# A change to a kernel

A Trainium2 kernel in Tile for eight cores. Each change is traced through the code before it is run; then its result is given, and at the end why.

## The inputs

From the reference program:

~~~python
kernel_name = 'mk_recurrent_d2_jaxref_r8_a46f0c'
~~~

The reference program's inputs, by name, type and shape, before any split over the cores:

~~~text
L0_attn_hidden_states: bfloat16 [8, 512, 256]
L0_attn_Wq: bfloat16 [256, 2048]
L0_attn_Wk: bfloat16 [256, 1024]
L0_attn_Wv: bfloat16 [256, 1024]
L0_attn_Wg: bfloat16 [256, 8]
L0_attn_Wc: bfloat16 [2048, 256]
L0_attn_bc: bfloat16 [256]
L0_ffn_Wr: bfloat16 [32, 256]
L0_ffn_br: bfloat16 [32]
L0_ffn_W1: bfloat16 [32, 128, 256]
L0_ffn_W2: bfloat16 [32, 256, 128]
L0_ffn_Ws1: bfloat16 [256, 256]
L0_ffn_Ws2: bfloat16 [256, 256]
L1_attn_Wu: bfloat16 [256, 256]
L1_attn_bu: bfloat16 [256]
L1_attn_Wv: bfloat16 [256, 256]
L1_attn_bv: bfloat16 [256]
L1_attn_Wg1: bfloat16 [64, 256]
L1_attn_bg1: bfloat16 [64]
L1_attn_Wg2: bfloat16 [256, 64]
L1_attn_bg2: bfloat16 [256]
L1_attn_conv_w: bfloat16 [256, 1, 3]
L1_attn_conv_b: bfloat16 [256]
L1_ffn_w_router: bfloat16 [256, 16]
L1_ffn_we1: bfloat16 [16, 256, 128]
L1_ffn_we3: bfloat16 [16, 256, 128]
L1_ffn_we2: bfloat16 [16, 128, 256]
L1_ffn_ws1: bfloat16 [256, 512]
L1_ffn_ws3: bfloat16 [256, 512]
L1_ffn_ws2: bfloat16 [512, 256]
~~~

## The kernel

This version passes the check below.

~~~python
from concourse import mybir
import concourse.bass as bass
from concourse.masks import make_identity
BF = mybir.dt.bfloat16
F32 = mybir.dt.float32
AF = mybir.ActivationFunctionType
ALU = mybir.AluOpType
AX = mybir.AxisListType
PSUM = bass.MemoryType.PSUM
DRAM = bass.MemoryType.DRAM
def input_shard_spec():
    return {"L0_attn_hidden_states": (("core_a", "core_b", "hbm"), None, None)}
def kernel(tc, ins, outs):
    nc = tc.nc
    V, S, G, T = nc.vector, nc.scalar, nc.gpsimd, nc.tensor
    out = outs[0]
    flip = [0]
    def evac(dst, src):
        flip[0] ^= 1
        if flip[0]:
            V.tensor_copy(dst, src)
        else:
            S.activation(dst, src, AF.Copy)
    with (
        tc.tile_pool(name="w", bufs=1) as w,
        tc.tile_pool(name="wk", bufs=2) as wk,
        tc.tile_pool(name="dr", bufs=1, space=DRAM) as dr,
        tc.tile_pool(name="psA", bufs=2, space=PSUM) as psA,
        tc.tile_pool(name="psC", bufs=2, space=PSUM) as psC,
        tc.tile_pool(name="psD", bufs=2, space=PSUM) as psD,
    ):
        def A(name="A"):
            return psA.tile([128, 1024], F32, tag="A", name=name)
        def C(name="C"):
            return psC.tile([128, 512], F32, tag="C", name=name)
        def D(name="D"):
            return psD.tile([128, 512], F32, tag="D", name=name)
        def Cb(name="Cb"):
            return psC.tile([128, 1024], BF, tag="C", name=name)
        def W(shape, dt, name, tag=None):
            return w.tile(shape, dt, name=name, tag=tag or name)
        def load(name, shape, ap, tag=None):
            t = W(shape, BF, name, tag)
            nc.sync.dma_start(out=t[:], in_=ap)
            return t
        def load_T(name, src, rows, cols):
            t = W([128, cols // 128, rows], BF, name)
            nc.sync.dma_start_transpose(out=t[:], in_=src[:, :])
            return t
        x_in = ins["L0_attn_hidden_states"]
        xb = load("xb", [128, 4, 256], x_in.rearrange("o (a p) c -> p (o a) c", p=128))
        wg = load("wg", [128, 2, 8], ins["L0_attn_Wg"].rearrange("(k p) n -> p k n", p=128))
        wrT = load_T("wrT", ins["L0_ffn_Wr"], 32, 256)
        br = load("br", [1, 32], ins["L0_ffn_br"].rearrange("(o n) -> o n", o=1))
        wkv = W([128, 2, 2, 1024], BF, "wkv", "t_kv")
        wkk, wv = wkv[:, 0], wkv[:, 1]
        nc.sync.dma_start(out=wkk, in_=ins["L0_attn_Wk"].rearrange("(k p) n -> p k n", p=128))
        wq = load("wq", [128, 2, 2048], ins["L0_attn_Wq"].rearrange("(k p) n -> p k n", p=128), "t_q")
        nc.sync.dma_start(out=wv, in_=ins["L0_attn_Wv"].rearrange("(k p) n -> p k n", p=128))
        ident = W([128, 128], BF, "ident")
        make_identity(nc, ident[:])
        ones1 = W([1, 128], BF, "ones1")
        V.memset(ones1[:], 1.0)
        mhalf = W([128, 4], F32, "mhalf")
        V.memset(mhalf[:], -0.5)
        v = W([128, 4, 8, 129], BF, "v", "t_v")
        V.memset(v[:, :, :, 128:129], 1.0)
        offt = W([8, 1], F32, "offt")
        OFF = 6.906768
        V.memset(offt[:], OFF)
        identf = W([8, 8], F32, "identf")
        make_identity(nc, identf[:])
        def ln_half(src, a0, dst, nm, lo=None, tmp=None):
            st = W([128, 2, 6], F32, nm + "st")
            mv = W([128, 2, 2], F32, nm + "mv")
            rs = W([128, 2], F32, nm + "rs")
            for i in range(2):
                V.bn_stats(st[:, i, :], src[:, a0 + i, :])
            for i in range(2):
                V.bn_aggr(mv[:, i, :], st[:, i, :])
            V.tensor_scalar(rs[:], mv[:, :, 1], 1e-5, None, op0=ALU.add)
            G.tensor_tensor(rs[:], rs[:], mhalf[:, 0:2], op=ALU.pow)
            for i in range(2):
                V.tensor_scalar(dst[:, a0 + i, :], src[:, a0 + i, :], mv[:, i, 0:1], rs[:, i:i + 1],
                                op0=ALU.subtract, op1=ALU.mult)
            return mv, rs
        def tr_half(src, a0, dst, off):
            p = Cb("xTp")
            for k in range(2):
                for i in range(2):
                    T.transpose(p[:, k * 256 + i * 128:k * 256 + (i + 1) * 128],
                                src[:, a0 + i, k * 128:(k + 1) * 128], ident[:])
            evac(dst[:, :, off + a0 * 128:off + a0 * 128 + 256], p[:, 0:512].rearrange("p (k t) -> p k t", k=2))
        xn = W([128, 4, 256], BF, "xn", "t_xn")
        xT = W([128, 2, 512], BF, "xT0")
        stats = []
        for hf in range(2):
            stats.append(ln_half(xb, 2 * hf, xn, "n0%d" % hf))
            tr_half(xn, 2 * hf, xT, 0)
        gp = C("gp")
        for k in range(2):
            T.matmul(gp[0:8, :], wg[:, k, :], xT[:, k, :], start=k == 0, stop=k == 1)
        ga = W([8, 512], F32, "ga")
        gm = W([8, 512], F32, "gm")
        lg = W([8, 512], F32, "lg")
        S.activation(ga[:], gp[0:8, :], AF.Abs, bias=offt[:])
        V.tensor_scalar(gm[:], gp[0:8, :], OFF, 0.0, op0=ALU.add, op1=ALU.min)
        S.activation(ga[:], ga[:], AF.Exp, scale=-1.0)
        S.activation(ga[:], ga[:], AF.Ln, bias=1.0)
        V.tensor_tensor_scan(lg[:], gm[:], ga[:], 0.0, op0=ALU.add, op1=ALU.subtract)
        lgd = dr.tile([8, 512], F32, name="lgd")
        nc.sync.dma_start(out=lgd[:], in_=lg[:])
        def load_lgb(h):
            t = wk.tile([128, 4, 512], F32, name="lgb", tag="gb")
            nc.sync.dma_start(
                out=t[:].rearrange("p h t -> p (h t)"),
                in_=lgd[h:h + 4, :].rearrange("(o h) t -> o (h t)", o=1).to_broadcast([128, 2048]))
            return t
        kT = W([128, 8, 512], BF, "kT")
        qT = W([128, 16, 512], BF, "qT", "sh1")
        def proj(dst, wt, hp):
            p = A("pj")
            for i in range(2):
                for k in range(2):
                    T.matmul(p[:, i * 512:(i + 1) * 512], wt[:, k, (2 * hp + i) * 128:(2 * hp + i + 1) * 128],
                             xT[:, k, :], start=k == 0, stop=k == 1)
            evac(dst[:, 2 * hp:2 * hp + 2, :].rearrange("p a b -> p (a b)"), p[:])
        for hp in range(4):
            proj(kT, wkk, hp)
        ngp = C("ngp")
        for j in range(4):
            T.transpose(ngp[:, j * 8:(j + 1) * 8], lg[:, j * 128:(j + 1) * 128], identf[:])
        ng = W([128, 4, 8], F32, "ng")
        V.tensor_scalar(ng[:].rearrange("p a b -> p (a b)"), ngp[:, 0:32], -1.0, None, op0=ALU.mult)
        xnl = W([128, 4, 256], BF, "xnl", "t_xl")
        xn32 = W([128, 4, 256], F32, "xn32", "t_sl")
        xTl = W([128, 2, 512], BF, "xTl", "t_xTl")
        for hf in range(2):
            mv, rs = stats[hf]
            for i in range(2):
                V.tensor_scalar(xn32[:, 2 * hf + i, :], xb[:, 2 * hf + i, :], mv[:, i, 0:1], rs[:, i:i + 1],
                                op0=ALU.subtract, op1=ALU.mult)
            f = slice(2 * hf, 2 * hf + 2)
            V.tensor_tensor(xnl[:, f, :], xn32[:, f, :], xn[:, f, :], op=ALU.subtract)
            tr_half(xnl, 2 * hf, xTl, 0)
        rp = C("rp")
        for a in range(4):
            o = rp[:, a * 32:(a + 1) * 32]
            for k in range(2):
                T.matmul(o, xT[:, k, a * 128:(a + 1) * 128], wrT[:, k, :], start=k == 0, stop=False)
                T.matmul(o, xTl[:, k, a * 128:(a + 1) * 128], wrT[:, k, :], start=False, stop=False)
            T.matmul(o, ones1[:], br[:], start=False, stop=True)
        sg = W([128, 4, 8, 4], F32, "sg")
        sgf = sg[:].rearrange("p a g e -> p (a g e)")
        S.activation(sgf, rp[:, 0:128], AF.Exp, scale=-1.0)
        V.tensor_scalar(sgf, sgf, 1.0, None, op0=ALU.add)
        V.reciprocal(sgf, sgf)
        sg3 = sg[:].rearrange("p a g e -> p (a g) e")
        t4 = W([128, 8, 32], F32, "t4")
        a0, a1, a2, a3 = (sg3[:, :, i] for i in range(4))
        V.tensor_tensor(t4[:, 0, :], a0, a1, op=ALU.max)
        V.tensor_tensor(t4[:, 1, :], a0, a1, op=ALU.min)
        V.tensor_tensor(t4[:, 2, :], a2, a3, op=ALU.max)
        V.tensor_tensor(t4[:, 3, :], a2, a3, op=ALU.min)
        V.tensor_tensor(t4[:, 4, :], t4[:, 0, :], t4[:, 2, :], op=ALU.add)
        V.tensor_tensor(t4[:, 5, :], t4[:, 0, :], t4[:, 1, :], op=ALU.add)
        V.tensor_tensor(t4[:, 6, :], t4[:, 2, :], t4[:, 3, :], op=ALU.add)
        V.tensor_tensor(t4[:, 4, :], t4[:, 4, :], t4[:, 5, :], op=ALU.max)
        gw = W([128, 4, 8], F32, "gw")
        V.tensor_tensor(gw[:].rearrange("p a g -> p (a g)"), t4[:, 4, :], t4[:, 6, :], op=ALU.max)
        m8 = W([128, 4, 8], F32, "m8")
        for a in range(4):
            V.max(m8[:, a, :], gw[:, a, :])
        gk = W([128, 4, 8], F32, "gk")
        V.tensor_tensor(gk[:], gw[:], m8[:, :, 3:4].to_broadcast([128, 4, 8]), op=ALU.is_ge)
        ms = W([128, 4, 32], F32, "ms")
        V.tensor_tensor(ms[:].rearrange("p a (g e) -> p (a g) e", e=4), sg3,
                        gk[:].rearrange("p a g -> p (a g)").unsqueeze(2).to_broadcast([128, 32, 4]), op=ALU.mult)
        m8b = W([128, 4, 8], F32, "m8b")
        for a in range(4):
            V.max(m8b[:, a, :], ms[:, a, :])
        ek = W([128, 4, 32], F32, "ek")
        V.tensor_tensor(ek[:], ms[:], m8b[:, :, 5:6].to_broadcast([128, 4, 32]), op=ALU.is_ge)
        V.tensor_tensor(ms[:], ms[:], ek[:], op=ALU.mult)
        rsum = W([128, 4], F32, "rsum")
        V.reduce_sum(rsum[:], ms[:], axis=AX.X)
        V.tensor_scalar(rsum[:], rsum[:], 1e-20, None, op0=ALU.add)
        V.reciprocal(rsum[:], rsum[:])
        gate = W([128, 4, 32], BF, "gate")
        V.scalar_tensor_tensor(gate[:], ms[:], 2.5, rsum[:].unsqueeze(2).to_broadcast([128, 4, 32]),
                               op0=ALU.mult, op1=ALU.mult)
        gtp = Cb("gtp")
        for a in range(4):
            T.transpose(gtp[0:32, a * 128:(a + 1) * 128], gate[:, a, :], ident[:])
        gT = W([32, 512], BF, "gT")
        V.tensor_copy(gT[:], gtp[0:32, 0:512])
        gTd = dr.tile([32, 512], BF, name="gTd")
        nc.sync.dma_start(out=gTd[:], in_=gT[:])
        for hp in range(8):
            proj(qT, wq, hp)
        for a in range(4):
            p = A("vp")
            for i in range(2):
                for k in range(2):
                    T.matmul(p[:, i * 512:(i + 1) * 512], xT[:, k, a * 128:(a + 1) * 128],
                             wv[:, k, i * 512:(i + 1) * 512], start=k == 0, stop=k == 1)
            evac(v[:, a, :, 0:128], p[:].rearrange("p (h d) -> p h d", d=128))
        GA = W([128, 8, 384], BF, "GA", "t_GA")
        GB = W([128, 8, 896], BF, "GB")
        blkA = ((0, 0, 256, 0), (1, 128, 256, 256))
        blkB = ((0, 256, 512, 0), (1, 256, 512, 256), (2, 256, 512, 512), (3, 384, 512, 768))
        for h in range(8):
            if h % 4 == 0:
                lgb = load_lgb(h)
            for (Gt, blk) in ((GA, blkA), (GB, blkB)):
                for (j, t0, t1, o) in blk:
                    S.activation(Gt[:, h, o:o + t1 - t0], lgb[:, h % 4, t0:t1], AF.Exp, bias=ng[:, j, h:h + 1])
                    if t0 <= j * 128:
                        m = (j + 1) * 128 - t0
                        dg = Gt[:, h, o:o + m]
                        G.affine_select(dg, dg, pattern=[[1, m]], compare_op=ALU.is_ge, fill=0.0,
                                        base=t0 - j * 128, channel_multiplier=-1)
                    elif t0 < (j + 1) * 128:
                        raise AssertionError
        w1T = W([128, 2, 32, 128], BF, "w1T")
        nc.sync.dma_start_transpose(out=w1T[:].rearrange("p k e m -> p k (e m)"),
                                    in_=ins["L0_ffn_W1"].rearrange("e m d -> (e m) d"))
        w2T = W([128, 32, 256], BF, "w2T")
        nc.sync.dma_start_transpose(out=w2T[:].rearrange("p e d -> p (e d)").unsqueeze(1),
                                    in_=ins["L0_ffn_W2"].rearrange("e d m -> (e d) m"))
        wc = load("wc", [128, 16, 256], ins["L0_attn_Wc"].rearrange("(h p) n -> p h n", p=128))
        bc = load("bc", [1, 256], ins["L0_attn_bc"].rearrange("(o n) -> o n", o=1))
        ws1T = load_T("ws1T", ins["L0_ffn_Ws1"], 256, 256)
        ws2T = load_T("ws2T", ins["L0_ffn_Ws2"], 256, 256)
        def load_gates(src, e, hf):
            t = wk.tile([128, 16, 256], BF, name="gb")
            nc.sync.dma_start(
                out=t[:],
                in_=src[e:e + 16, hf * 256:(hf + 1) * 256].unsqueeze(0).to_broadcast([128, 16, 256]))
            return t
        SC = 1.0 / (128.0 ** 0.5)
        def attn_S(hf, h):
            w = 384 if hf == 0 else 896
            blk, Gt = (blkA, GA) if hf == 0 else (blkB, GB)
            a = wk.tile([128, 2, w], BF, name="at%d" % hf, tag="at")
            if hf == 0:
                p = A("S")
                for r in range(2):
                    for (j, t0, t1, o) in blk:
                        T.matmul(p[:, r * 512 + o:r * 512 + o + t1 - t0], kT[:, h, j * 128:(j + 1) * 128],
                                 qT[:, 2 * h + r, t0:t1], start=True, stop=True)
                S.activation(a[:], p[:].rearrange("p (r n) -> p r n", r=2)[:, :, 0:384], AF.Square, scale=SC)
                V.tensor_tensor(a[:], a[:], Gt[:, h, :].unsqueeze(1).to_broadcast([128, 2, 384]), op=ALU.mult)
            else:
                for r in range(2):
                    p = A("S")
                    for (j, t0, t1, o) in blk:
                        T.matmul(p[:, o:o + t1 - t0], kT[:, h, j * 128:(j + 1) * 128],
                                 qT[:, 2 * h + r, t0:t1], start=True, stop=True)
                    S.activation(a[:, r, :], p[:, 0:896], AF.Square, scale=SC)
                    V.tensor_tensor(a[:, r, :], a[:, r, :], Gt[:, h, :], op=ALU.mult)
            return a
        def attn_V(hf, h, a, yT):
            blk = blkA if hf == 0 else blkB
            yb = wk.tile([128, 2, 2, 128], BF, name="yb")
            rn = wk.tile([128, 2, 2], F32, name="rn")
            for i in range(2):
                it = 2 * hf + i
                p = C("y")
                for r in range(2):
                    for (j, t0, t1, o) in blk:
                        if j > it:
                            continue
                        c = o + it * 128 - t0
                        T.matmul(p[:, r * 129:(r + 1) * 129], a[:, r, c:c + 128], v[:, j, h, :],
                                 start=j == 0, stop=j == it)
                pv = p[:, 0:258].rearrange("p (c d) -> p c d", d=129)
                V.tensor_scalar(rn[:, i, :], pv[:, :, 128], 1e-6, None, op0=ALU.add)
                V.reciprocal(rn[:, i, :], rn[:, i, :])
                V.tensor_tensor(yb[:, i, :, :], pv[:, :, 0:128],
                                rn[:, i, :].unsqueeze(2).to_broadcast([128, 2, 128]), op=ALU.mult)
            nc.sync.dma_start_transpose(out=yT[:, h, :, :], in_=yb[:].rearrange("p i r d -> p (i r d)"))
        def moe0_up(hf, g, gb):
            n = 4 if g < 8 else 2
            p = A("h")
            for i in range(n):
                for k in range(2):
                    l = w1T[:, k, 4 * g + i, :] if g < 8 else ws1T[:, k, i * 128:(i + 1) * 128]
                    T.matmul(p[:, i * 256:(i + 1) * 256], l, xT[:, k, hf * 256:(hf + 1) * 256],
                             start=k == 0, stop=k == 1)
            r = wk.tile([128, 1024], BF, name="r", bufs=3)
            S.activation(r[:, 0:n * 256], p[:, 0:n * 256], AF.Relu)
            q = wk.tile([128, 1024], BF, name="q", bufs=3)
            V.tensor_tensor(q[:, 0:n * 256], r[:, 0:n * 256], r[:, 0:n * 256], op=ALU.mult)
            if g < 8:
                o = 4 * (g % 4)
                V.tensor_tensor(q[:], q[:], gb[:, o:o + 4, :].rearrange("p a b -> p (a b)"), op=ALU.mult)
            return q
        def moe0_down(g, q, acc):
            n = 4 if g < 8 else 2
            for i in range(n):
                for a in range(2):
                    T.matmul(acc[:, a * 256:(a + 1) * 256], q[:, i * 256 + a * 128:i * 256 + (a + 1) * 128],
                             w2T[:, 4 * g + i, :] if g < 8 else ws2T[:, i, :],
                             start=g == 0 and i == 0 and a == 0, stop=g == 8 and i == n - 1,
                             skip_group_check=True)
        def flat(t):
            return t.rearrange("p a b -> p (a b)")
        x1 = W([128, 4, 256], F32, "x1")
        def l0_tail(hf, yT, acc):
            p = C("wcp")
            for c in range(2):
                o = p[:, c * 256:(c + 1) * 256]
                T.matmul(o, ones1[:], bc[:], start=True, stop=False)
                for h in range(16):
                    T.matmul(o, yT[:, h // 2, 2 * c + h % 2, :], wc[:, h, :], start=False, stop=h == 15)
            f = slice(2 * hf, 2 * hf + 2)
            sl = wk.tile([128, 2, 256], F32, name="sl", tag="r", bufs=3)
            S.activation(flat(sl[:]), acc[:], AF.Silu)
            V.tensor_tensor(flat(sl[:]), p[:], flat(sl[:]), op=ALU.mult)
            V.tensor_tensor(x1[:, f, :], sl[:], xb[:, f, :], op=ALU.add)
        def layer0(hf, after_first):
            acc = D("acc")
            yT = wk.tile([128, 8, 4, 128], BF, name="yT", bufs=1)
            gbs = [load_gates(gTd, 0, hf), load_gates(gTd, 16, hf)]
            prev = None
            for i in range(9):
                a = attn_S(hf, i) if i < 8 else None
                q = moe0_up(hf, i, gbs[i // 4] if i < 8 else None)
                if i == 0 and after_first is not None:
                    after_first()
                if prev is not None:
                    attn_V(hf, i - 1, prev[0], yT)
                    moe0_down(i - 1, prev[1], acc)
                prev = (a, q)
            moe0_down(8, prev[1], acc)
            return yT, acc
        def l1_weights():
            Ld = {}
            Ld["wuT"] = load_T("wuT", ins["L1_attn_Wu"], 256, 256)
            Ld["wvT"] = load_T("wvT", ins["L1_attn_Wv"], 256, 256)
            Ld["wg1T"] = load_T("wg1T", ins["L1_attn_Wg1"], 64, 256)
            wg2 = load("wg2", [128, 2, 64], ins["L1_attn_Wg2"].rearrange("(k p) n -> p k n", p=128))
            cwt = load("cwt", [128, 2, 3], ins["L1_attn_conv_w"].rearrange("(k p) o n -> p k (o n)", p=128))
            Ld["cb"] = load("cb", [1, 256], ins["L1_attn_conv_b"].rearrange("(o n) -> o n", o=1))
            b4 = W([128, 4, 2], BF, "b4")
            with nc.allow_non_contiguous_dma(reason="small bias loads"):
                for i, n in enumerate(("L1_attn_bu", "L1_attn_bv", "L1_attn_bg2")):
                    nc.sync.dma_start(out=b4[:, i, :], in_=ins[n].rearrange("(k p) -> p k", p=128))
                nc.sync.dma_start(out=b4[0:64, 3, 0:1], in_=ins["L1_attn_bg1"].rearrange("(p o) -> p o", o=1))
            Ld["wr1"] = load("wr1", [128, 2, 16], ins["L1_ffn_w_router"].rearrange("(k p) n -> p k n", p=128))
            e1 = W([128, 16, 2, 128], BF, "e1", "t_q")
            e3 = W([128, 16, 2, 128], BF, "e3", "t_kv")
            for t, n in ((e1, "L1_ffn_we1"), (e3, "L1_ffn_we3")):
                for k in range(2):
                    nc.sync.dma_start(out=t[:, :, k, :], in_=ins[n][:, k * 128:(k + 1) * 128, :].rearrange("e p h -> p e h"))
            Ld["e1"], Ld["e3"] = e1, e3
            bias = W([128, 4, 2], F32, "bias")
            V.tensor_copy(bias[:, 0:3, :], b4[:, 0:3, :])
            V.tensor_copy(bias[0:64, 3, 0:1], b4[0:64, 3, 0:1])
            hb = W([128, 2], F32, "hb")
            V.tensor_scalar(hb[:], bias[:, 2, :], 0.5, None, op0=ALU.mult)
            Ld["bias"], Ld["hb"] = bias, hb
            dg = W([128, 2, 3, 128], BF, "dg")
            cwf = W([128, 2, 3], F32, "cwf")
            V.tensor_copy(cwf[:], cwt[:])
            for k in range(2):
                for t in range(3):
                    G.tensor_scalar(dg[:, k, t, :], ident[:], cwf[:, k, t:t + 1], 1.0, op0=ALU.mult, op1=ALU.mult)
            Ld["dg"] = dg
            wg2T = W([64, 2, 128], BF, "wg2T")
            wtp = Cb("wtp")
            for k in range(2):
                T.transpose(wtp[0:64, k * 128:(k + 1) * 128], wg2[:, k, :], ident[:])
            V.tensor_copy(wg2T[:].rearrange("p a b -> p (a b)"), wtp[0:64, 0:256])
            Ld["wg2T"] = wg2T
            return Ld
        zT = W([128, 2, 514], BF, "zT", "t_xTl")
        xn1 = W([128, 4, 256], BF, "xn1", "t_xl")
        cTd = dr.tile([16, 512], BF, name="cTd")
        cT = W([16, 512], BF, "cT")
        go = W([128, 2, 512], BF, "go")
        kc = W([128, 2, 512], F32, "kc")
        zr = W([128, 256], F32, "zr")
        V.memset(zr[:], 0.0)
        def l1_head(hf):
            if hf == 0:
                V.memset(zT[:, :, 0:1], 0.0)
                V.memset(zT[:, :, 513:514], 0.0)
            ln_half(x1, 2 * hf, xn1, "n1%d" % hf)
            tr_half(xn1, 2 * hf, zT, 1)
            rp = C("rp1")
            for a in range(2):
                t0 = 1 + (2 * hf + a) * 128
                for k in range(2):
                    T.matmul(rp[:, a * 16:(a + 1) * 16], zT[:, k, t0:t0 + 128], Ld["wr1"][:, k, :],
                             start=k == 0, stop=k == 1)
            def w2(nm, n=16):
                return wk.tile([128, 2, n], F32, name=nm, bufs=1)
            lo, n8, dd, mk, th = w2("lo"), w2("n8", 8), w2("dd"), w2("mk"), w2("th")
            V.tensor_copy(flat(lo[:]), rp[:, 0:32])
            for a in range(2):
                V.max(n8[:, a, :], lo[:, a, :])
            V.tensor_tensor(dd[:], lo[:], n8[:, :, 0:1].to_broadcast([128, 2, 16]), op=ALU.subtract)
            V.tensor_tensor(mk[:], lo[:], n8[:, :, 3:4].to_broadcast([128, 2, 16]), op=ALU.is_ge)
            S.activation(th[:], dd[:], AF.Tanh, scale=0.5)
            V.tensor_scalar(dd[:], th[:], -1.0, 1.0, op0=ALU.mult, op1=ALU.add)
            V.reciprocal(dd[:], dd[:])
            V.scalar_tensor_tensor(dd[:], th[:], 1.0, dd[:], op0=ALU.add, op1=ALU.mult)
            V.tensor_tensor(dd[:], dd[:], mk[:], op=ALU.mult)
            rs1 = wk.tile([128, 2], F32, name="rs1", bufs=1)
            V.reduce_sum(rs1[:], dd[:], axis=AX.X)
            V.reciprocal(rs1[:], rs1[:])
            cw = wk.tile([128, 2, 16], BF, name="cw", bufs=1)
            V.scalar_tensor_tensor(cw[:], dd[:], 0.8, rs1[:].unsqueeze(2).to_broadcast([128, 2, 16]),
                                   op0=ALU.mult, op1=ALU.mult)
            ctp = Cb("ctp")
            for a in range(2):
                T.transpose(ctp[0:16, a * 128:(a + 1) * 128], cw[:, a, :], ident[:])
            h = slice(hf * 256, (hf + 1) * 256)
            V.tensor_copy(cT[:, h], ctp[0:16, 0:256])
            nc.sync.dma_start(out=cTd[:, h], in_=cT[:, h])
            return load_gates(cTd, 0, hf)
        def l1_attn(hf):
            z = zT[:, :, 1 + hf * 256:1 + (hf + 1) * 256]
            bias, hb = Ld["bias"], Ld["hb"]
            p = A("hg")
            for k in range(2):
                T.matmul(p[0:64, 0:256], Ld["wg1T"][:, k, :], z[:, k, :], start=k == 0, stop=k == 1)
            hg = wk.tile([64, 256], BF, name="hg", bufs=1)
            S.activation(hg[:], p[0:64, 0:256], AF.Relu, bias=bias[0:64, 3, 0:1])
            gt = wk.tile([128, 2, 256], F32, name="gt", tag="r", bufs=3)
            for m in range(2):
                o = p[:, 512 + m * 256:512 + (m + 1) * 256]
                T.matmul(o, Ld["wg2T"][:, m, :], hg[:], start=True, stop=True)
                S.activation(gt[:, m, :], o, AF.Tanh, bias=hb[:, m:m + 1], scale=0.5)
            V.tensor_scalar(gt[:], gt[:], 1.0, None, op0=ALU.add)
            p = A("uv")
            uv = wk.tile([128, 2, 2, 256], F32, name="uvg", tag="at")
            for u, wt in enumerate((Ld["wuT"], Ld["wvT"])):
                for m in range(2):
                    o = p[:, u * 512 + m * 256:u * 512 + (m + 1) * 256]
                    for k in range(2):
                        T.matmul(o, wt[:, k, m * 128:(m + 1) * 128], z[:, k, :], start=k == 0, stop=k == 1)
                    V.scalar_tensor_tensor(uv[:, u, m, :], o, bias[:, u, m:m + 1], gt[:, m, :],
                                           op0=ALU.add, op1=ALU.mult)
            h = slice(hf * 256, (hf + 1) * 256)
            for m in range(2):
                V.tensor_tensor_scan(kc[:, m, h], uv[:, 0, m, :], zr[:],
                                     0.0 if hf == 0 else kc[:, m, 255:256], op0=ALU.add, op1=ALU.add)
                V.scalar_tensor_tensor(go[:, m, h], kc[:, m, h], 0.25, uv[:, 1, m, :], op0=ALU.mult, op1=ALU.mult)
        sa1 = W([128, 4, 256], F32, "sa1")
        def l1_mix(hf):
            p = C("s1p")
            dg = Ld["dg"]
            for c in range(2):
                a = 2 * hf + c
                o = p[:, c * 256:(c + 1) * 256]
                T.matmul(o, ones1[:], Ld["cb"][:], start=True, stop=False, skip_group_check=True)
                for k in range(2):
                    for t in range(3):
                        T.matmul(o[:, k * 128:(k + 1) * 128], zT[:, k, a * 128 + t:a * 128 + t + 128], dg[:, k, t, :],
                                 start=False, stop=False, skip_group_check=True)
                for k in range(2):
                    T.matmul(o, go[:, k, a * 128:(a + 1) * 128], Ld["wuT"][:, k, :], start=False, stop=k == 1,
                             skip_group_check=True)
            evac(flat(sa1[:, 2 * hf:2 * hf + 2, :]), p[:])
        def moe1_up(hf, g, cbt):
            z = zT[:, :, 1 + hf * 256:1 + (hf + 1) * 256]
            p = A("ab")
            for u in range(2):
                for i in range(2):
                    for k in range(2):
                        if g < 8:
                            l = (Ld["e1"], Ld["e3"])[u][:, 2 * g + i, k, :]
                        else:
                            x = 2 * (g - 8) + i
                            l = (s1, s3)[u][:, k, x * 128:(x + 1) * 128]
                        T.matmul(p[:, u * 512 + i * 256:u * 512 + (i + 1) * 256], l, z[:, k, :],
                                 start=k == 0, stop=k == 1)
            r = wk.tile([128, 512], BF, name="r1", tag="r", bufs=3)
            S.activation(r[:], p[:, 0:512], AF.Silu)
            q = wk.tile([128, 512], BF, name="q1", tag="q", bufs=3)
            if g < 8:
                V.tensor_tensor(r[:], r[:], flat(cbt[:, 2 * g:2 * g + 2, :]), op=ALU.mult)
                V.tensor_tensor(q[:], p[:, 512:1024], r[:], op=ALU.mult)
            else:
                V.scalar_tensor_tensor(q[:], p[:, 512:1024], 0.2, r[:], op0=ALU.mult, op1=ALU.mult)
            return q
        def moe1_down(g, q, acc):
            for i in range(2):
                for a in range(2):
                    T.matmul(acc[:, a * 256:(a + 1) * 256], q[:, i * 256 + a * 128:i * 256 + (a + 1) * 128],
                             e2[:, 2 * g + i, :] if g < 8 else s2[:, 2 * (g - 8) + i, :],
                             start=g == 0 and i == 0 and a == 0, stop=g == 9 and i == 1,
                             skip_group_check=True)
        every = None
        def l1_tail(hf, acc):
            f = slice(2 * hf, 2 * hf + 2)
            sl = wk.tile([128, 2, 256], F32, name="sl", tag="r", bufs=3)
            mine = wk.tile([128, 512], BF, name="mine", tag="yb")
            for c in range(2):
                S.activation(sl[:, c, :], acc[:, c * 256:(c + 1) * 256], AF.Silu)
                V.tensor_tensor(sl[:, c, :], sl[:, c, :], sa1[:, 2 * hf + c, :], op=ALU.mult)
                V.tensor_tensor(mine[:, c * 256:(c + 1) * 256], sl[:, c, :], x1[:, 2 * hf + c, :], op=ALU.add)
            ev = every[:, hf, :, :]
            with tc.collective(replica_groups=[list(range(8))], shared_outs=[ev], sems=1) as cc:
                (recv,) = cc.sems
                inc = cc.remote_dma_broadcast_einops(ev, mine[:], remote_sem=recv, repeat="R p f -> S p R f")
                cc.wait_inc(recv, inc, acquire=[ev])
            for c in range(2):
                a = 2 * hf + c
                nc.sync.dma_start(out=out[:, a * 128:(a + 1) * 128, :].rearrange("r p c -> p r c"),
                                  in_=ev.rearrange("p r (a c) -> p r a c", a=2)[:, :, c, :])
        st0 = layer0(0, None)
        Ld = {}
        def mid():
            Ld.update(l1_weights())
            l0_tail(0, *st0)
            st["cb0"] = l1_head(0)
            e2 = W([128, 16, 256], BF, "e2", "t_GA")
            nc.sync.dma_start(out=e2[:], in_=ins["L1_ffn_we2"].rearrange("e p d -> p e d"))
            st["e2"] = e2
        st = {}
        st1 = layer0(1, mid)
        e2 = st["e2"]
        ss = W([128, 3, 1024], BF, "ss", "t_v")
        s1 = ss[:, 0, :].rearrange("p (k n) -> p k n", k=2)
        s3 = ss[:, 1, :].rearrange("p (k n) -> p k n", k=2)
        s2 = ss[:, 2, :].rearrange("p (k n) -> p k n", k=4)
        nc.sync.dma_start(out=s1, in_=ins["L1_ffn_ws1"].rearrange("(k p) n -> p k n", p=128))
        nc.sync.dma_start(out=s3, in_=ins["L1_ffn_ws3"].rearrange("(k p) n -> p k n", p=128))
        nc.sync.dma_start(out=s2, in_=ins["L1_ffn_ws2"].rearrange("(k p) n -> p k n", p=128))
        cbs = [st["cb0"], None]
        every = W([128, 2, 8, 512], BF, "every", "sh1")
        def layer1(hf, after):
            acc = D("bcc")
            prev = None
            for g in range(10):
                q = moe1_up(hf, g, cbs[hf])
                if prev is not None:
                    moe1_down(g - 1, prev, acc)
                prev = q
                if g in after:
                    after[g]()
            moe1_down(9, prev, acc)
            return acc
        l1_attn(0)
        def chainB():
            l0_tail(1, *st1)
            cbs[1] = l1_head(1)
        def lateB():
            l1_attn(1)
            l1_mix(0)
        acc = layer1(0, {0: chainB, 6: lateB})
        l1_tail(0, acc)
        acc = layer1(1, {2: lambda: l1_mix(1)})
        l1_tail(1, acc)
~~~

## The check

Each version is built for the chip and then run in the instruction-level simulator with its race detector on. The run must end, and the outputs must be finite and agree with the reference within bounds. A version can fail by a data race, a semaphore race, a deadlock, NaN or inf, wrong values, a read of memory that it has not written, or a refusal by the build. The simulator fills memory that was never written with NaN and refuses most reads of bytes that still belong to an earlier tile. Tile gives a tile its slot at its first write; tiles of one tag take their slots in the order in which the code first writes them, while other ready work may be reordered; a deadlock over slots is found when the kernel is built.

## Change 1, to the kernel above

~~~diff
--- before.py
+++ after.py
@@ -27,14 +27,14 @@
         tc.tile_pool(name="dr", bufs=1, space=DRAM) as dr,
         tc.tile_pool(name="psA", bufs=2, space=PSUM) as psA,
         tc.tile_pool(name="psC", bufs=2, space=PSUM) as psC,
-        tc.tile_pool(name="psD", bufs=2, space=PSUM) as psD,
+        tc.tile_pool(name="psD", bufs=1, space=PSUM) as psD,
     ):
         def A(name="A"):
             return psA.tile([128, 1024], F32, tag="A", name=name)
         def C(name="C"):
             return psC.tile([128, 512], F32, tag="C", name=name)
-        def D(name="D"):
-            return psD.tile([128, 512], F32, tag="D", name=name)
+        def D(i, name="D", bf=False):
+            return psD.tile([128, 1024] if bf else [128, 512], BF if bf else F32, tag="D%d" % i, name=name)
         def Cb(name="Cb"):
             return psC.tile([128, 1024], BF, tag="C", name=name)
         def W(shape, dt, name, tag=None):
@@ -84,8 +84,8 @@
                 V.tensor_scalar(dst[:, a0 + i, :], src[:, a0 + i, :], mv[:, i, 0:1], rs[:, i:i + 1],
                                 op0=ALU.subtract, op1=ALU.mult)
             return mv, rs
-        def tr_half(src, a0, dst, off):
-            p = Cb("xTp")
+        def tr_half(src, a0, dst, off, p=None):
+            p = Cb("xTp") if p is None else p
             for k in range(2):
                 for i in range(2):
                     T.transpose(p[:, k * 256 + i * 128:k * 256 + (i + 1) * 128],
@@ -100,22 +100,27 @@
         gp = C("gp")
         for k in range(2):
             T.matmul(gp[0:8, :], wg[:, k, :], xT[:, k, :], start=k == 0, stop=k == 1)
-        ga = W([8, 512], F32, "ga")
-        gm = W([8, 512], F32, "gm")
+        gam = W([8, 2, 512], F32, "gam", "sa1")
+        ga, gm = gam[:, 0, :], gam[:, 1, :]
         lg = W([8, 512], F32, "lg")
-        S.activation(ga[:], gp[0:8, :], AF.Abs, bias=offt[:])
-        V.tensor_scalar(gm[:], gp[0:8, :], OFF, 0.0, op0=ALU.add, op1=ALU.min)
-        S.activation(ga[:], ga[:], AF.Exp, scale=-1.0)
-        S.activation(ga[:], ga[:], AF.Ln, bias=1.0)
-        V.tensor_tensor_scan(lg[:], gm[:], ga[:], 0.0, op0=ALU.add, op1=ALU.subtract)
-        lgd = dr.tile([8, 512], F32, name="lgd")
-        nc.sync.dma_start(out=lgd[:], in_=lg[:])
-        def load_lgb(h):
-            t = wk.tile([128, 4, 512], F32, name="lgb", tag="gb")
-            nc.sync.dma_start(
-                out=t[:].rearrange("p h t -> p (h t)"),
-                in_=lgd[h:h + 4, :].rearrange("(o h) t -> o (h t)", o=1).to_broadcast([128, 2048]))
-            return t
+        S.activation(ga, gp[0:8, :], AF.Abs, bias=offt[:])
+        V.tensor_scalar(gm, gp[0:8, :], OFF, 0.0, op0=ALU.add, op1=ALU.min)
+        S.activation(ga, ga, AF.Exp, scale=-1.0)
+        S.activation(ga, ga, AF.Ln, bias=1.0)
+        V.tensor_tensor_scan(lg[:], gm, ga, 0.0, op0=ALU.add, op1=ALU.subtract)
+        lg3 = W([96, 512], BF, "lg3")
+        lm = W([8, 512], BF, "lm")
+        G.memset(lg3[:], 0.0)
+        sel = W([96, 8, 128], BF, "sel")
+        G.memset(sel[:], 0.0)
+        for q in range(3):
+            G.affine_select(sel[:], sel[:], pattern=[[-1, 8], [0, 128]], compare_op=ALU.not_equal, fill=1.0,
+                            base=-32 * q, channel_multiplier=1)
+        V.tensor_copy(lg3[0:8, :], lg[:])
+        V.tensor_tensor(ga, lg[:], lg3[0:8, :], op=ALU.subtract)
+        V.tensor_copy(lm[:], ga)
+        G.tensor_copy(lg3[32:40, :], lm[:])
+        V.tensor_tensor(lg3[64:72, :], ga, lm[:], op=ALU.subtract)
         kT = W([128, 8, 512], BF, "kT")
         qT = W([128, 16, 512], BF, "qT", "sh1")
         def proj(dst, wt, hp):
@@ -132,8 +137,26 @@
             T.transpose(ngp[:, j * 8:(j + 1) * 8], lg[:, j * 128:(j + 1) * 128], identf[:])
         ng = W([128, 4, 8], F32, "ng")
         V.tensor_scalar(ng[:].rearrange("p a b -> p (a b)"), ngp[:, 0:32], -1.0, None, op0=ALU.mult)
+        GA = W([128, 8, 384], BF, "GA", "t_GA")
+        GB = W([128, 8, 896], BF, "GB")
+        blkA = ((0, 0, 256, 0), (1, 128, 256, 256))
+        blkB = ((0, 256, 512, 0), (1, 256, 512, 256), (2, 256, 512, 512), (3, 384, 512, 768))
+        def gates(hf, h, ring):
+            Gt, blk = (GA, blkA) if hf == 0 else (GB, blkB)
+            p = D(ring, "lgp")
+            T.matmul(p[:, 0:256], sel[:, h, :], lg3[:, hf * 256:(hf + 1) * 256], start=True, stop=True)
+            for (j, t0, t1, o) in blk:
+                S.activation(Gt[:, h, o:o + t1 - t0], p[:, t0 - hf * 256:t1 - hf * 256], AF.Exp,
+                             bias=ng[:, j, h:h + 1])
+                if t0 <= j * 128:
+                    m = (j + 1) * 128 - t0
+                    d = Gt[:, h, o:o + m]
+                    G.affine_select(d, d, pattern=[[1, m]], compare_op=ALU.is_ge, fill=0.0,
+                                    base=t0 - j * 128, channel_multiplier=-1)
+        for h in range(8):
+            gates(0, h, h % 2)
         xnl = W([128, 4, 256], BF, "xnl", "t_xl")
-        xn32 = W([128, 4, 256], F32, "xn32", "t_sl")
+        xn32 = W([128, 4, 256], F32, "xn32", "kc")
         xTl = W([128, 2, 512], BF, "xTl", "t_xTl")
         for hf in range(2):
             mv, rs = stats[hf]
@@ -205,23 +228,6 @@
                     T.matmul(p[:, i * 512:(i + 1) * 512], xT[:, k, a * 128:(a + 1) * 128],
                              wv[:, k, i * 512:(i + 1) * 512], start=k == 0, stop=k == 1)
             evac(v[:, a, :, 0:128], p[:].rearrange("p (h d) -> p h d", d=128))
-        GA = W([128, 8, 384], BF, "GA", "t_GA")
-        GB = W([128, 8, 896], BF, "GB")
-        blkA = ((0, 0, 256, 0), (1, 128, 256, 256))
-        blkB = ((0, 256, 512, 0), (1, 256, 512, 256), (2, 256, 512, 512), (3, 384, 512, 768))
-        for h in range(8):
-            if h % 4 == 0:
-                lgb = load_lgb(h)
-            for (Gt, blk) in ((GA, blkA), (GB, blkB)):
-                for (j, t0, t1, o) in blk:
-                    S.activation(Gt[:, h, o:o + t1 - t0], lgb[:, h % 4, t0:t1], AF.Exp, bias=ng[:, j, h:h + 1])
-                    if t0 <= j * 128:
-                        m = (j + 1) * 128 - t0
-                        dg = Gt[:, h, o:o + m]
-                        G.affine_select(dg, dg, pattern=[[1, m]], compare_op=ALU.is_ge, fill=0.0,
-                                        base=t0 - j * 128, channel_multiplier=-1)
-                    elif t0 < (j + 1) * 128:
-                        raise AssertionError
         w1T = W([128, 2, 32, 128], BF, "w1T")
         nc.sync.dma_start_transpose(out=w1T[:].rearrange("p k e m -> p k (e m)"),
                                     in_=ins["L0_ffn_W1"].rearrange("e m d -> (e m) d"))
@@ -294,7 +300,7 @@
             V.tensor_tensor(q[:, 0:n * 256], r[:, 0:n * 256], r[:, 0:n * 256], op=ALU.mult)
             if g < 8:
                 o = 4 * (g % 4)
-                V.tensor_tensor(q[:], q[:], gb[:, o:o + 4, :].rearrange("p a b -> p (a b)"), op=ALU.mult)
+                G.tensor_tensor(q[:], q[:], gb[:, o:o + 4, :].rearrange("p a b -> p (a b)"), op=ALU.mult)
             return q
         def moe0_down(g, q, acc):
             n = 4 if g < 8 else 2
@@ -308,7 +314,7 @@
             return t.rearrange("p a b -> p (a b)")
         x1 = W([128, 4, 256], F32, "x1")
         def l0_tail(hf, yT, acc):
-            p = C("wcp")
+            p = D(hf, "wcp")
             for c in range(2):
                 o = p[:, c * 256:(c + 1) * 256]
                 T.matmul(o, ones1[:], bc[:], start=True, stop=False)
@@ -320,15 +326,19 @@
             V.tensor_tensor(flat(sl[:]), p[:], flat(sl[:]), op=ALU.mult)
             V.tensor_tensor(x1[:, f, :], sl[:], xb[:, f, :], op=ALU.add)
         def layer0(hf, after_first):
-            acc = D("acc")
+            acc = D(hf, "acc")
             yT = wk.tile([128, 8, 4, 128], BF, name="yT", bufs=1)
             gbs = [load_gates(gTd, 0, hf), load_gates(gTd, 16, hf)]
+            if hf == 0:
+                Ld.update(l1_weights())
             prev = None
             for i in range(9):
                 a = attn_S(hf, i) if i < 8 else None
                 q = moe0_up(hf, i, gbs[i // 4] if i < 8 else None)
                 if i == 0 and after_first is not None:
                     after_first()
+                if hf == 0 and i < 8:
+                    gates(1, i, 1)
                 if prev is not None:
                     attn_V(hf, i - 1, prev[0], yT)
                     moe0_down(i - 1, prev[1], acc)
@@ -388,8 +398,8 @@
                 V.memset(zT[:, :, 0:1], 0.0)
                 V.memset(zT[:, :, 513:514], 0.0)
             ln_half(x1, 2 * hf, xn1, "n1%d" % hf)
-            tr_half(xn1, 2 * hf, zT, 1)
-            rp = C("rp1")
+            tr_half(xn1, 2 * hf, zT, 1, D(hf, "xTp1", True))
+            rp = D(hf, "rp1")
             for a in range(2):
                 t0 = 1 + (2 * hf + a) * 128
                 for k in range(2):
@@ -414,7 +424,7 @@
             cw = wk.tile([128, 2, 16], BF, name="cw", bufs=1)
             V.scalar_tensor_tensor(cw[:], dd[:], 0.8, rs1[:].unsqueeze(2).to_broadcast([128, 2, 16]),
                                    op0=ALU.mult, op1=ALU.mult)
-            ctp = Cb("ctp")
+            ctp = D(hf, "ctp", True)
             for a in range(2):
                 T.transpose(ctp[0:16, a * 128:(a + 1) * 128], cw[:, a, :], ident[:])
             h = slice(hf * 256, (hf + 1) * 256)
@@ -465,57 +475,58 @@
                     T.matmul(o, go[:, k, a * 128:(a + 1) * 128], Ld["wuT"][:, k, :], start=False, stop=k == 1,
                              skip_group_check=True)
             evac(flat(sa1[:, 2 * hf:2 * hf + 2, :]), p[:])
-        def moe1_up(hf, g, cbt):
-            z = zT[:, :, 1 + hf * 256:1 + (hf + 1) * 256]
+        def moe1_up(t0, n, g, cbt):
+            ne = 512 // n
+            z = zT[:, :, 1 + t0:1 + t0 + n]
             p = A("ab")
+            sh = g * ne >= 16
             for u in range(2):
-                for i in range(2):
+                for i in range(ne):
+                    x = g * ne + i - (16 if sh else 0)
                     for k in range(2):
-                        if g < 8:
-                            l = (Ld["e1"], Ld["e3"])[u][:, 2 * g + i, k, :]
-                        else:
-                            x = 2 * (g - 8) + i
-                            l = (s1, s3)[u][:, k, x * 128:(x + 1) * 128]
-                        T.matmul(p[:, u * 512 + i * 256:u * 512 + (i + 1) * 256], l, z[:, k, :],
+                        l = (s1, s3)[u][:, k, x * 128:(x + 1) * 128] if sh else (Ld["e1"], Ld["e3"])[u][:, x, k, :]
+                        T.matmul(p[:, u * 512 + i * n:u * 512 + (i + 1) * n], l, z[:, k, :],
                                  start=k == 0, stop=k == 1)
-            r = wk.tile([128, 512], BF, name="r1", tag="r", bufs=3)
-            S.activation(r[:], p[:, 0:512], AF.Silu)
+            r = wk.tile([128, ne, n], BF, name="r1", tag="r", bufs=3)
+            S.activation(flat(r[:]), p[:, 0:512], AF.Silu)
             q = wk.tile([128, 512], BF, name="q1", tag="q", bufs=3)
-            if g < 8:
-                V.tensor_tensor(r[:], r[:], flat(cbt[:, 2 * g:2 * g + 2, :]), op=ALU.mult)
-                V.tensor_tensor(q[:], p[:, 512:1024], r[:], op=ALU.mult)
+            if not sh:
+                c = t0 % 256
+                V.tensor_tensor(r[:], r[:], cbt[:, ne * g:ne * (g + 1), c:c + n], op=ALU.mult)
+                V.tensor_tensor(q[:], p[:, 512:1024], flat(r[:]), op=ALU.mult)
             else:
-                V.scalar_tensor_tensor(q[:], p[:, 512:1024], 0.2, r[:], op0=ALU.mult, op1=ALU.mult)
+                V.scalar_tensor_tensor(q[:], p[:, 512:1024], 0.2, flat(r[:]), op0=ALU.mult, op1=ALU.mult)
             return q
-        def moe1_down(g, q, acc):
-            for i in range(2):
-                for a in range(2):
-                    T.matmul(acc[:, a * 256:(a + 1) * 256], q[:, i * 256 + a * 128:i * 256 + (a + 1) * 128],
-                             e2[:, 2 * g + i, :] if g < 8 else s2[:, 2 * (g - 8) + i, :],
-                             start=g == 0 and i == 0 and a == 0, stop=g == 9 and i == 1,
-                             skip_group_check=True)
+        def moe1_down(n, g, q, acc):
+            ne = 512 // n
+            for i in range(ne):
+                x = g * ne + i
+                for a in range(n // 128):
+                    o = i * n + a * 128
+                    T.matmul(acc[:, a * 256:(a + 1) * 256], q[:, o:o + 128],
+                             e2[:, x, :] if x < 16 else s2[:, x - 16, :],
+                             start=x == 0 and a == 0, stop=x == 19, skip_group_check=True)
         every = None
-        def l1_tail(hf, acc):
-            f = slice(2 * hf, 2 * hf + 2)
+        def l1_tail(t0, n, acc):
+            a0, na = t0 // 128, n // 128
             sl = wk.tile([128, 2, 256], F32, name="sl", tag="r", bufs=3)
             mine = wk.tile([128, 512], BF, name="mine", tag="yb")
-            for c in range(2):
+            for c in range(na):
                 S.activation(sl[:, c, :], acc[:, c * 256:(c + 1) * 256], AF.Silu)
-                V.tensor_tensor(sl[:, c, :], sl[:, c, :], sa1[:, 2 * hf + c, :], op=ALU.mult)
-                V.tensor_tensor(mine[:, c * 256:(c + 1) * 256], sl[:, c, :], x1[:, 2 * hf + c, :], op=ALU.add)
-            ev = every[:, hf, :, :]
+                V.tensor_tensor(sl[:, c, :], sl[:, c, :], sa1[:, a0 + c, :], op=ALU.mult)
+                V.tensor_tensor(mine[:, c * 256:(c + 1) * 256], sl[:, c, :], x1[:, a0 + c, :], op=ALU.add)
+            ev = every[:, a0 * 2048:(a0 + na) * 2048].rearrange("p (r f) -> p r f", r=8)
             with tc.collective(replica_groups=[list(range(8))], shared_outs=[ev], sems=1) as cc:
                 (recv,) = cc.sems
-                inc = cc.remote_dma_broadcast_einops(ev, mine[:], remote_sem=recv, repeat="R p f -> S p R f")
+                inc = cc.remote_dma_broadcast_einops(ev, mine[:, 0:na * 256], remote_sem=recv, repeat="R p f -> S p R f")
                 cc.wait_inc(recv, inc, acquire=[ev])
-            for c in range(2):
-                a = 2 * hf + c
+            for c in range(na):
+                a = a0 + c
                 nc.sync.dma_start(out=out[:, a * 128:(a + 1) * 128, :].rearrange("r p c -> p r c"),
-                                  in_=ev.rearrange("p r (a c) -> p r a c", a=2)[:, :, c, :])
+                                  in_=ev.rearrange("p r (a c) -> p r a c", a=na)[:, :, c, :])
+        Ld = {}
         st0 = layer0(0, None)
-        Ld = {}
         def mid():
-            Ld.update(l1_weights())
             l0_tail(0, *st0)
             st["cb0"] = l1_head(0)
             e2 = W([128, 16, 256], BF, "e2", "t_GA")
@@ -532,18 +543,19 @@
         nc.sync.dma_start(out=s3, in_=ins["L1_ffn_ws3"].rearrange("(k p) n -> p k n", p=128))
         nc.sync.dma_start(out=s2, in_=ins["L1_ffn_ws2"].rearrange("(k p) n -> p k n", p=128))
         cbs = [st["cb0"], None]
-        every = W([128, 2, 8, 512], BF, "every", "sh1")
-        def layer1(hf, after):
-            acc = D("bcc")
+        every = W([128, 8192], BF, "every", "sh1")
+        def layer1(t0, n, ring, cbt, after):
+            acc = D(ring, "bcc")
             prev = None
-            for g in range(10):
-                q = moe1_up(hf, g, cbs[hf])
+            ng1 = 20 * n // 512
+            for g in range(ng1):
+                q = moe1_up(t0, n, g, cbt)
                 if prev is not None:
-                    moe1_down(g - 1, prev, acc)
+                    moe1_down(n, g - 1, prev, acc)
                 prev = q
                 if g in after:
                     after[g]()
-            moe1_down(9, prev, acc)
+            moe1_down(n, ng1 - 1, prev, acc)
             return acc
         l1_attn(0)
         def chainB():
@@ -552,7 +564,9 @@
         def lateB():
             l1_attn(1)
             l1_mix(0)
-        acc = layer1(0, {0: chainB, 6: lateB})
-        l1_tail(0, acc)
-        acc = layer1(1, {2: lambda: l1_mix(1)})
-        l1_tail(1, acc)
+        acc = layer1(0, 256, 0, cbs[0], {0: chainB, 6: lateB})
+        l1_tail(0, 256, acc)
+        acc = layer1(256, 128, 1, cbs[1], {2: lambda: l1_mix(1)})
+        l1_tail(256, 128, acc)
+        acc = layer1(384, 128, 0, cbs[1], {})
+        l1_tail(384, 128, acc)
~~~

### Trace

1. The hunks in order.
 - psD goes from one tag with 2 buffers to bufs=1 with tags D0 and D1; D() takes a ring number and may be bf16.
 - tr_half takes an optional PSUM tile.
 - ga and gm become halves of `gam` (tag sa1). The DRAM bounce lgd/load_lgb goes; lg3, lm and sel arrive.
 - gates() fills GA early through PSUM; xn32 moves to tag kc; the old gate loop goes.
 - The moe0 gate product moves to GpSimd.
 - The wcp, xTp1, rp1 and ctp tiles move from C to D(hf).
 - l1_weights runs in layer0(0); gates(1,i,1) runs in that loop.
 - moe1_up, l1_tail and layer1 take (t0, n), moe1_down takes n. `every` becomes flat, and there are three collectives.

2. PSUM space. psA is 2 x 4 KiB (4 banks), psC 2 banks, D0 and D1 one each: 8 banks. `[128, 1024]` bf16 is 2 KiB, the same bank size as the fp32 form.

3. SBUF. ga and gm (2 x 2048 B) fold into sa1 (8 x 2 x 512 F32 uses 4096 B per partition, equal to sa1). xn32 (4096 B) folds into kc (2 x 512 x 4 = 4096 B). Added: lg3 1024, lm 1024, sel 2048. Net is 4096 B less. gam is last read by the lg3[64:72] subtract, long before l1_mix writes sa1; xn32 is last read by the xnl subtract, before l1_attn writes kc.

4. Does sel pick the right rows? The affine value is p - h - 32q. not_equal keeps the old value except at p = h + 32q, where 1.0 is filled. For h=0 rows 0, 32, 64; for h=7 rows 7, 39, 71, all below 96. lg3 holds hi in 0:8, mid in 32:40, lo in 64:72, and zeros elsewhere from the memset. The matmul of sel[96,128] with lg3[96,256] therefore gives hi+mid+lo in fp32 on all 128 partitions. The residual is kept in fp32 (`V.tensor_tensor(ga, lg[:], lg3[0:8, :]...)`), so three bf16 pieces carry about 24 bits.

5. Are those writes legal and ordered? Inputs of both Vector subtracts start in quadrant 0, so the mixed-quadrant hang in the Trainium skill's VectorE page does not arise. Outputs start at 32 and 64, each 8 partitions. `G.tensor_copy(lg3[32:40, :], lm[:])` reads partitions 0-7 and writes 32-39; the skill does not say whether GpSimd may shift, so a small doubt stays. For the GpSimd page's warning about unordered Q7 cores: the copy waits for lm, written by Vector after `V.tensor_copy(lg3[0:8, :], lg[:])`, which waits for the lg3 memset. The memset has completed by then.

6. Gate blocks. hf=0: j=0 reads p[:,0:256] into o=0; j=1 reads p[:,128:256] into 256; total 384. hf=1: j=0,1,2 read p[:,0:256] into 0, 256, 512; j=3 reads p[:,128:256] into 768; total 896. Masks: hf=1 j=2 has m=384-256=128, base 0; j=3 has m=128, base 0. j=0,1 at t0=256 lie wholly below the diagonal. ng exists before the first gates call. All eight heads of GB are written in layer0(0) at i=0..7, before layer0(1) reads them.

7. The one-buffer rings: can D0 stall for ever? First writes on D0: gate tiles h=0,2,4,6, acc0, wcp0, xTp1, rp1, ctp, bcc(0), bcc(384). In l0_tail the wcp matmuls precede in code `S.activation(flat(sl[:]), acc[:], AF.Silu)`, the last read of acc0, and wcp needs its bank. Does Silu depend on wcp? It reads acc and writes sl, tag r with three slots; the r tile before sl is freed by the q product. Silu is ready without wcp and may be scheduled ahead, being different work on another engine. It frees acc0, wcp starts, and the product with p follows. No cycle.

8. D1: gate tiles h=1,3,5,7, then gates(1,0..7), acc1, wcp1, xTp1, rp1, ctp, bcc(256). acc1 is first written at layer0(1) i=1; mid at i=0 uses D0 only. wcp1 repeats step 7 in chainB. bcc(0) on D0 is first written at layer1 g=1, after ctp of mid was copied to cT. Within l1_head each tile's evacuation precedes and feeds the next: xTp1 to zT, rp1 to lo, ctp to cT. bcc(384) waits for the Silu reads of l1_tail(0), which need nothing from it.

9. l1_weights early. `Ld = {}` now stands before `st0 = layer0(0, None)`, and the function and its inputs are defined earlier. e1 takes wq's slot and e3 wkv's; all q, k and v projections are already issued by then. e2 takes GA's slot only in mid, after layer0(0) read GA. w2T, wc and the rest are unchanged.

10. Tag gb. The lgb tiles vanish; order is hf0's two, hf1's two, cb0, cbs[1]. cb0 takes the slot freed after moe0_up(1,3), cbs[1] the one freed after g=7. cbs[1] serves both 128-token passes and nothing takes its slot afterwards.

11. moe1 indices. n=256: ne=2, 10 groups; g=8 gives x=0,1 shared. n=128: ne=4, 5 groups; g=3 covers experts 12..15; g=4 has sh true, x=0..3, s1 columns to 512. Gate columns: t0=256 gives c=0, t0=384 gives c=128. Down: x runs 0..19, start only at x=0, a=0, stop at 19. For n=256 the a=1 half's first matmul finds bits cleared over the bank and overwrites, as the PSUM page describes. s2 index x-16 is at most 3.

12. The output side. every is 8192 bf16 = 16384 B, equal to qT's slot. Slices 0:4096, 4096:6144, 6144:8192 are disjoint; rearranged with r=8 they give f=512, 256, 256, matching mine[:, 0:na*256]. Columns 256:512 of mine are unwritten for na=1 but not sent. out rows a=0,1,2,3 are each stored once. sa1 for a=2,3 is written by l1_mix(1) after g=2 of five, ahead of l1_tail(256).

13. Third `mine` on tag yb with two slots: it reuses the first mine's slot while that broadcast may still read it? Tile's release depends on all accessors, the broadcast among them; how the collective tracks the local read and assigns its semaphore is not printed. A mild risk remains.

14. GpSimd product on q: both operands and the output are SBUF, shapes [128,1024] each; legal.

15. Weighing: no certain fault was found. The riskiest access is wcp0 written into acc's only bank, closed by the Silu line that needs only acc and sl. Lesser doubts are the GpSimd partition shift and the third collective's slot reuse. The forecast is that the version passes.

Verdict before the run: it passes the check (chance of passing: 79 in 100).

### Result

The version passed the check.

## Why change 1 passed

A near version was refused by the build:

~~~text
ValueError: Not enough space for pool "wk" with 47.21875 kb per partition, max_allocated=0 in MemoryType.SB. There was 44.3125 kb per partition left
Pool allocated at kernel.py:33
~~~

From that version to this one:

~~~diff
--- before.py
+++ after.py
@@ -101,12 +101,12 @@
         for k in range(2):
             T.matmul(gp[0:8, :], wg[:, k, :], xT[:, k, :], start=k == 0, stop=k == 1)
-        ga = W([8, 512], F32, "ga")
-        gm = W([8, 512], F32, "gm")
+        gam = W([8, 2, 512], F32, "gam", "sa1")
+        ga, gm = gam[:, 0, :], gam[:, 1, :]
         lg = W([8, 512], F32, "lg")
-        S.activation(ga[:], gp[0:8, :], AF.Abs, bias=offt[:])
-        V.tensor_scalar(gm[:], gp[0:8, :], OFF, 0.0, op0=ALU.add, op1=ALU.min)
-        S.activation(ga[:], ga[:], AF.Exp, scale=-1.0)
-        S.activation(ga[:], ga[:], AF.Ln, bias=1.0)
-        V.tensor_tensor_scan(lg[:], gm[:], ga[:], 0.0, op0=ALU.add, op1=ALU.subtract)
+        S.activation(ga, gp[0:8, :], AF.Abs, bias=offt[:])
+        V.tensor_scalar(gm, gp[0:8, :], OFF, 0.0, op0=ALU.add, op1=ALU.min)
+        S.activation(ga, ga, AF.Exp, scale=-1.0)
+        S.activation(ga, ga, AF.Ln, bias=1.0)
+        V.tensor_tensor_scan(lg[:], gm, ga, 0.0, op0=ALU.add, op1=ALU.subtract)
         lg3 = W([96, 512], BF, "lg3")
         lm = W([8, 512], BF, "lm")
@@ -118,8 +118,8 @@
                             base=-32 * q, channel_multiplier=1)
         V.tensor_copy(lg3[0:8, :], lg[:])
-        V.tensor_tensor(ga[:], lg[:], lg3[0:8, :], op=ALU.subtract)
-        V.tensor_copy(lm[:], ga[:])
+        V.tensor_tensor(ga, lg[:], lg3[0:8, :], op=ALU.subtract)
+        V.tensor_copy(lm[:], ga)
         G.tensor_copy(lg3[32:40, :], lm[:])
-        V.tensor_tensor(lg3[64:72, :], ga[:], lm[:], op=ALU.subtract)
+        V.tensor_tensor(lg3[64:72, :], ga, lm[:], op=ALU.subtract)
         kT = W([128, 8, 512], BF, "kT")
         qT = W([128, 16, 512], BF, "qT", "sh1")
@@ -157,5 +157,5 @@
             gates(0, h, h % 2)
         xnl = W([128, 4, 256], BF, "xnl", "t_xl")
-        xn32 = W([128, 4, 256], F32, "xn32", "t_sl")
+        xn32 = W([128, 4, 256], F32, "xn32", "kc")
         xTl = W([128, 2, 512], BF, "xTl", "t_xTl")
         for hf in range(2):
~~~

SBUF was the tight place. The change adds `lg3` (1024 B), `lm` (1024 B) and `sel` (2048 B), 4096 B per partition; an 8-row tile still costs its bytes on every partition. The near version added these but kept `ga` and `gm` separate (2 x 2048 B) and `xn32` on its own tag `t_sl` (4096 B). Its message gives 44.3125 KiB left against 47.21875 KiB for "wk", a shortage of 2.90625 KiB.

This version frees 8192 B. `gam = W([8, 2, 512], F32, "gam", "sa1")` and `xn32 = W([128, 4, 256], F32, "xn32", "kc")` each fit exactly into a 4096 B slot that exists anyway. That leaves 52.3125 KiB, a margin of 5.09375 KiB. The wk tiles are the same in both.

The deciding rule is the message's: a pool must fit in what is left. That tiles of one tag share a slot comes from Tile.

The sharing is sound because lifetimes do not overlap. `V.tensor_tensor(lg3[64:72, :], ga, lm[:], op=ALU.subtract)` is the last read of `gam`, long before `l1_mix` fills `sa1`. The last reads of `xn32` make `xnl`, before `l1_attn` writes `kc`.

The trace in hindsight. The forecast was right. Step 3 decided it: 4096 B added, 8192 B folded away, net 4096 B less than a kernel that already fitted. The near version's figures agree: 44.3125 KiB plus 8 is 52.3125, so the starting kernel had 48.3125 left against 47.21875, only 1.09375 KiB to spare. The trace did not see how thin that was, and ranked the single-buffer PSUM ring as riskiest instead.



The run settles, for the checker only, the doubts in steps 5 and 13: the GpSimd copy into `lg3[32:40, :]`, and the third `mine` on tag `yb`. Both rested on behaviour the printed lines do not show. Neither is settled on a chip (not run).

To carry over. When a change adds tiles to a single-buffer pool and SBUF is nearly full, net the bytes per partition against the tiles folded onto existing tags, and check that each folded tile's last read precedes the tag's next first write.
